# A change to a kernel

A Trainium2 kernel in Tile for eight cores. Each change is traced through the code before it is run; then its result is given, and at the end why.

## The reference

~~~python
import numpy as np
import jax
import jax.numpy as jnp
def _softmax(x, axis=-1):
    return jax.nn.softmax(x, axis=axis)
def _gelu(x):
    return jax.nn.gelu(x, approximate=True)
def _silu(x):
    return jax.nn.silu(x)
def _sigmoid(x):
    return jax.nn.sigmoid(x)
def _layernorm(x, axis=-1, eps=1e-5):
    m = jnp.mean(x, axis=axis, keepdims=True)
    v = jnp.var(x, axis=axis, keepdims=True)
    return (x - m) / jnp.sqrt(v + eps)
def _scatter_add(tgt, idx, src, axis=0):
    return tgt.at[idx].add(src)
def _segment_sum(src, seg, n):
    return jax.ops.segment_sum(src, seg, n)
kernel_name = 'mk_adj_resnorm_d2_adj_256_1b742d'
def setup_float32(seed: int = 0):
    np.random.seed(seed)
    _w = jnp.asarray
    def _rec_inputs():
        import jax
        import jax.numpy as jnp
        _gk = jax.random.key(0)
        x = -0.0005207 + 1.001 * jax.random.normal(jax.random.fold_in(_gk, 1), (8192, 256), jnp.float32)
        _a = jax.random.bernoulli(jax.random.fold_in(_gk, 2), 0.00390625, (8192, 8192))
        _af = _a.astype(jnp.float32)
        _af = _af * jax.random.uniform(jax.random.fold_in(_gk, 3), (8192, 8192), jnp.float32, 0.05, 0.999999)
        adj = _af
        return x, adj
    x, adj = _rec_inputs()
    def _L0_gnn_setup():
        import jax, jax.numpy as jnp
        import numpy as np
        N = 8192
        D = 256
        DENSITY = 0.02
        key = jax.random.key(0)
        k1, k2, k3, k4 = jax.random.split(key, 4)
        inputs = jax.random.normal(k1, (N, D), dtype=jnp.float32)
        vals = jax.random.uniform(k2, (N, N), dtype=jnp.float32, minval=0.1, maxval=1.0)
        mask = jax.random.uniform(k3, (N, N), dtype=jnp.float32) < DENSITY
        adj = jnp.where(mask, vals, 0.0)
        H_v = 0.1 * jax.random.normal(k4, (D, 1), dtype=jnp.float32)
        return {'inputs': inputs, 'adj': adj, 'H_v': H_v}
    _L0_gnn_all = _L0_gnn_setup()
    _L0_gnn_in = {k: v for k, v in _L0_gnn_all.items() if k in ('H_v', )}
    del _L0_gnn_all
    def _L1_gnn_setup():
        import jax, jax.numpy as jnp
        import numpy as np
        N = 8192
        D_IN = 256
        D_OUT = 256
        key = jax.random.key(0)
        k1, k2, k3 = jax.random.split(key, 3)
        x = jax.random.normal(k1, (N, D_IN), dtype=jnp.float32)
        adj = jax.random.uniform(k2, (N, N), dtype=jnp.float32)
        W = jax.random.normal(k3, (D_OUT, D_IN), dtype=jnp.float32) * (1.0 / np.sqrt(D_IN))
        return {'x': x, 'adj': adj, 'W': W}
    _L1_gnn_all = _L1_gnn_setup()
    _L1_gnn_in = {k: v for k, v in _L1_gnn_all.items() if k in ('W', )}
    del _L1_gnn_all
    return {
        "x": x,
        "adj": adj,
        "L0_gnn_H_v": _L0_gnn_in["H_v"],
        "L1_gnn_W": _L1_gnn_in["W"],
    }
def reference_float32(x, adj, L0_gnn_H_v, L1_gnn_W):
    import jax
    import jax.numpy as jnp
    def _L0_gnn_ref(inputs, adj, H_v):
        import jax, jax.numpy as jnp
        import numpy as np
        N = 8192
        D = 256
        DENSITY = 0.02
        scores = jnp.squeeze(inputs @ H_v, -1)
        mask = adj != 0.0
        logits = adj * scores[None, :]
        neg = jnp.asarray(jnp.finfo(logits.dtype).min, logits.dtype)
        logits = jnp.where(mask, logits, neg)
        m = jnp.max(logits, axis=1, keepdims=True)
        e = jnp.where(mask, jnp.exp(logits - m), 0.0)
        s = jnp.sum(e, axis=1, keepdims=True)
        weights = e / jnp.where(s > 0, s, 1.0)
        return weights @ inputs
    def _L1_gnn_ref(x, adj, W):
        import jax, jax.numpy as jnp
        import numpy as np
        N = 8192
        D_IN = 256
        D_OUT = 256
        A_hat = adj + jnp.eye(adj.shape[0], dtype=adj.dtype)
        d_inv_sqrt = jnp.sum(A_hat, axis=1) ** (-0.5)
        A_norm = d_inv_sqrt[:, None] * A_hat * d_inv_sqrt[None, :]
        support = x @ W.T
        out = A_norm @ support
        return jax.nn.relu(out)
    x = _layernorm(x + _L0_gnn_ref(x, adj, L0_gnn_H_v), axis=-1)
    x = _layernorm(x + _L1_gnn_ref(x, adj, L1_gnn_W), axis=-1)
    return x
_drawn_inputs = setup_float32
def setup_float32(seed=0):
    import zlib
    import numpy as np
    out = dict(_drawn_inputs(seed))
    spreads = {}
    factors = {}
    for name, (base, spread) in spreads.items():
        noise = np.random.default_rng([zlib.crc32(name.encode()), seed]).standard_normal(out[name].shape)
        drawn = base * np.exp(spread * noise) if base else spread * noise
        out[name] = jnp.asarray(drawn.astype(out[name].dtype))
    for name, factor in factors.items():
        out[name] = (out[name] * factor).astype(out[name].dtype)
    return out
def setup_inputs():
    return {k: jnp.asarray(v).astype(jnp.bfloat16) for k, v in setup_float32(0).items()}
def reference(**inputs):
    out = reference_float32(**{k: v.astype(jnp.float32) for k, v in inputs.items()})
    return jax.tree.map(lambda v: v.astype(jnp.bfloat16), out)
~~~

## The kernel

This version passes the check below.

~~~python
import contextlib
import concourse.bass as bass
from concourse import mybir
BF = mybir.dt.bfloat16
F32 = mybir.dt.float32
ALU = mybir.AluOpType
ACT = mybir.ActivationFunctionType
GROUPS = [list(range(8))]
ORDER = [(0, r) for r in range(8)] + [(1, r) for r in (5, 6, 7, 0, 1, 2, 3, 4)]
LAG = 4
WARM = {32: 4, 33: 6, 34: 6, 35: 4}
NE = 7
S_MAX = 20.0
SUM_MIN, SUM_MAX = 1e-20, 1e30
O_T = 0
O_OWN = O_T + 16 * 8192
O_Y0 = O_OWN + 4096
O_NAT = O_Y0 + 16512
O_X = O_NAT + 4 * 4096
O_E = O_X + 3 * 4128
O_M = O_E + NE * 2048
O_END = O_M + 3 * 4096
def input_shard_spec():
    return {"adj": (("core_a", "core_b", "hbm"), None)}
def kernel(tc, ins, outs):
    nc = tc.nc
    x, adj, hv, w = ins["x"], ins["adj"], ins["L0_gnn_H_v"], ins["L1_gnn_W"]
    out = outs[0]
    adj_v = adj[:, :].rearrange("(t a h) (r q k) -> h r q a t k", t=16, a=32, h=2, r=8, q=4)
    x_v = x[:, :].rearrange("(r q c b e) d -> r q b c (e d)", r=8, q=4, c=4, b=32, e=2)
    x_first = x[0:1024, :].rearrange("(q c b e) d -> c q b (e d)", q=4, c=4, b=32, e=2)
    out_v = out[:, :].rearrange("(r q c b e) d -> e c q b r d", r=8, q=4, c=4, b=32, e=2)
    with contextlib.ExitStack() as stack:
        stack.enter_context(tc.manual_schedule())
        mem = stack.enter_context(tc.tile_pool(name="mem", bufs=1))
        ps = stack.enter_context(tc.tile_pool(name="ps", bufs=4, space=bass.MemoryType.PSUM))
        at = [O_END]
        def small(shape, dt, name):
            size = 2 if dt == BF else 4
            for n in shape[1:]:
                size *= n
            t = mem.tile(shape, dt, name=name, offset=at[0])
            at[0] += (size + 31) // 32 * 32
            return t
        T = {}
        for n, hr in enumerate(ORDER):
            if n < 15:
                T[hr] = mem.tile([128, 4, 16, 32, 2], BF, name=f"T{n}", offset=O_T + 8192 * n)
        own = mem.tile([128, 4, 2, 256], BF, name="own", offset=O_OWN)
        wt = small([128, 2, 256], BF, "wt")
        ident = small([128, 128], BF, "ident")
        ones = small([128, 1], BF, "ones")
        mhalf = small([128, 4], F32, "mhalf")
        eps = small([128, 1], F32, "eps")
        warm = small([128, 1], F32, "warm")
        s0 = small([128, 8], F32, "s0")
        s0_c = small([128, 8], F32, "s0_c")
        s_c = small([128, 64], F32, "s_c")
        s_loc = small([128, 8], F32, "s_loc")
        s_all = small([128, 8, 8], F32, "s_all")
        hv_t = small([128, 2], BF, "hv_t")
        yl0 = small([128, 4, 258], BF, "yl0")
        dk = [small([128, 2, 4], F32, f"dk{h}") for h in range(2)]
        deg1 = small([128, 4], F32, "deg1")
        okl = small([128, 8], F32, "okl")
        ok_all = small([128, 8, 8], F32, "ok_all")
        okm = small([128, 2], F32, "okm")
        bad = small([128, 1], BF, "bad")
        flag = small([1, 1], mybir.dt.int32, "flag")
        hv_b = mem.tile([128, 256], BF, name="hv_b", offset=O_Y0)
        w_sb = mem.tile([128, 2, 256], BF, name="w_sb", offset=O_Y0 + 512)
        ots = [mem.tile([128, 4, 2, 128], BF, name=f"ot{b}", offset=O_Y0 + 1536 + 2048 * b) for b in range(2)]
        prods = [mem.tile([128, 256], F32, name=f"prod{k}", offset=O_Y0 + 5632 + 1024 * k) for k in range(8)]
        xbuf = [mem.tile([128, 4, 516], BF, name=f"xs{i}", offset=O_X + 4128 * i) for i in range(3)]
        def lhs(t, c, e, v):
            return t[:, c].rearrange("p (v u) a e -> p v e (u a)", v=4)[:, v, e]
        class Post:
            def __init__(self, h, acc, z, xt, yl, tag, extra_deg, rows, dk, n=""):
                self.rows, self.dk = rows, dk
                self.h, self.acc, self.z, self.xt, self.yl, self.tag, self.extra = h, acc, z, xt, yl, tag, extra_deg
                self.mv = small([128, 4, 2], F32, f"mv{h}{n}")
                self.pw = small([128, 2, 4], F32, f"pw{h}{n}")
                self.st = small([128, 4, 8], F32, f"st{h}{n}")
                self.pt, self.py = {}, {}
            def sums(self, v):
                acc, st, pw = self.acc[v], self.st, self.pw
                nc.vector.tensor_scalar(
                    out=st[:, v, 0:1], in0=acc[:, 0:1], scalar1=acc[:, 257:258], scalar2=1e-30, op0=ALU.add, op1=ALU.max
                )
                more = self.extra[:, v : v + 1] if self.extra is not None else 1.0
                nc.vector.tensor_scalar(
                    out=pw[:, v // 2, v % 2 : v % 2 + 1], in0=acc[:, 258:259], scalar1=more, scalar2=None, op0=ALU.add
                )
            def recip(self, p):
                for v in (2 * p, 2 * p + 1):
                    nc.vector.reciprocal(out=self.st[:, v, 1:2], in_=self.st[:, v, 0:1])
            def mix(self, v):
                nc.vector.scalar_tensor_tensor(
                    out=self.z[:, v, :], in0=self.acc[v][:, 1:257], scalar=self.st[:, v, 1:2],
                    in1=self.rows[:, v, self.h, :], op0=ALU.mult, op1=ALU.add,
                )
            def mix_act(self, v):
                nc.scalar.activation(
                    out=self.z[:, v, :], in_=self.acc[v][:, 1:257], func=ACT.Copy, scale=self.st[:, v, 1:2]
                )
            def mix_add(self, v):
                nc.gpsimd.tensor_tensor(
                    out=self.z[:, v, :], in0=self.z[:, v, :], in1=self.rows[:, v, self.h, :], op=ALU.add
                )
            def stats(self, v):
                nc.vector.bn_stats(out=self.st[:, v, 2:8], in_=self.z[:, v, :])
            def aggr(self, p):
                for v in (2 * p, 2 * p + 1):
                    nc.vector.bn_aggr(out=self.mv[:, v, :], in_=self.st[:, v, 2:8])
            def check(self):
                ok, total = okl[:, 4 * self.h : 4 * self.h + 4], self.st[:, :, 0]
                nc.vector.tensor_scalar(out=ok, in0=total, scalar1=SUM_MAX, scalar2=None, op0=ALU.is_le)
                nc.vector.scalar_tensor_tensor(out=ok, in0=total, scalar=SUM_MIN, in1=ok, op0=ALU.is_ge, op1=ALU.mult)
            def power(self, p):
                nc.vector.tensor_scalar(
                    out=self.pw[:, p, 2:4], in0=self.mv[:, 2 * p : 2 * p + 2, 1], scalar1=1e-5, scalar2=None, op0=ALU.add
                )
            def power_root(self, p):
                nc.gpsimd.tensor_tensor(out=self.dk[:, p], in0=self.pw[:, p], in1=mhalf[:], op=ALU.pow)
            def norm_act(self, v):
                st = self.st[:, v]
                nc.vector.scalar_tensor_tensor(
                    out=st[:, 2:3], in0=self.mv[:, v, 0:1], scalar=-1.0, in1=self.dk[:, v // 2, 2 + v % 2 : 3 + v % 2],
                    op0=ALU.mult, op1=ALU.mult,
                )
            def norm_act2(self, v):
                st = self.st[:, v]
                nc.scalar.activation(
                    out=self.rows[:, v, self.h, :], in_=self.z[:, v, :], func=ACT.Identity, bias=st[:, 2:3],
                    scale=self.dk[:, v // 2, 2 + v % 2 : 3 + v % 2],
                )
            def norm(self, v):
                nc.vector.tensor_scalar(
                    out=self.rows[:, v, self.h, :], in0=self.z[:, v, :], scalar1=self.mv[:, v, 0:1],
                    scalar2=self.dk[:, v // 2, 2 + v % 2 : 3 + v % 2], op0=ALU.subtract, op1=ALU.mult,
                )
            def flip(self, p):
                self.pt[p] = ps.tile([128, 2, 2, 128], BF, name=f"pt{self.h}", tag=self.tag)
                for j in range(2):
                    v = 2 * p + j
                    for ic in range(2):
                        nc.tensor.transpose(
                            self.pt[p][:, j, ic, :], self.rows[:, v, self.h, ic * 128 : ic * 128 + 128], ident[:]
                        )
            def copy(self, p, eng):
                src = self.pt[p][:].rearrange("p v i r -> p (v i r)")
                dst = self.xt[:, 2 * p : 2 * p + 2].rearrange("p v d -> p (v d)")
                if eng is nc.scalar:
                    nc.scalar.activation(out=dst, in_=src, func=ACT.Copy)
                else:
                    nc.vector.tensor_copy(out=dst, in_=src)
            def weigh(self, p):
                self.py[p] = ps.tile([128, 2, 256], F32, name=f"py{self.h}", tag=self.tag)
                for j in range(2):
                    for ic in range(2):
                        nc.tensor.matmul(
                            self.py[p][:, j, :], lhsT=self.xt[:, 2 * p + j, ic * 128 : ic * 128 + 128], rhs=wt[:, ic, :],
                            start=(j == 0 and ic == 0), stop=(j == 1 and ic == 1),
                        )
            def scale(self, v, eng):
                src, d = self.py[v // 2][:, v % 2, :], self.dk[:, v // 2, v % 2 : v % 2 + 1]
                if eng is nc.scalar:
                    nc.scalar.activation(out=self.yl[:, v, 0:256], in_=src, func=ACT.Copy, scale=d)
                else:
                    nc.vector.tensor_scalar(out=self.yl[:, v, 0:256], in0=src, scalar1=d, scalar2=None, op0=ALU.mult)
        nats = {}
        def load_nat(m):
            if m >= 32:
                return
            h, r = ORDER[m // 2]
            nat = mem.tile([128, 8, 256], BF, name="nat", tag="nat", bufs=4, offset=O_NAT)
            nats[m] = nat
            for q in range(4):
                nc.sync.dma_start(
                    out=nat[32 * q : 32 * q + 32], in_=adj_v[h, r, q, :, 8 * (m % 2) : 8 * (m % 2) + 8, :]
                )
        def flip_nat(m):
            if m >= 32:
                return
            hr, th = ORDER[m // 2], m % 2
            if hr not in T:
                T[hr] = mem.tile([128, 4, 16, 32, 2], BF, name="T15", offset=O_T + 8192 * 15)
            nc.vector.transpose(
                out=T[hr][:].rearrange("p c (v u) a e -> p c v u (a e)", v=4).bitcast(F32)[:, :, :, 2 * th : 2 * th + 2, :],
                in_=nats.pop(m)[:].bitcast(F32).rearrange("p (u v) (c b) -> p c v u b", u=2, c=4),
            )
        def load_x(n):
            if n in (8, 9, 10) or n >= 16:
                return
            for q in range(4):
                nc.sync.dma_start(out=xbuf[n % 3][32 * q : 32 * q + 32, :, 2:514], in_=x_v[ORDER[n][1], q])
        first_cm = tc.collective(replica_groups=GROUPS, shared_outs=[s_all[:]], sems=1)
        first_cc = first_cm.__enter__()
        nc.sync.dma_start(out=xbuf[0][:, 0, 2:514], in_=x_first[0])
        nc.gpsimd.dma_start(out=hv_b[:], in_=hv[:, :].rearrange("d o -> o d").to_broadcast([128, 256]))
        load_nat(0)
        load_nat(1)
        pid = nc.sync.partition_id()
        x_own_v = x[bass.ds(pid * 1024, 1024), :].rearrange("(q c b e) d -> q b c (e d)", q=4, c=4, b=32, e=2)
        own_f = own[:].rearrange("p c e d -> p c (e d)")
        for q in range(4):
            nc.sync.dma_start(out=own_f[32 * q : 32 * q + 32], in_=x_own_v[q])
        load_nat(2)
        load_nat(3)
        load_x(1)
        nc.vector.memset(ident[:], 1.0)
        nc.gpsimd.affine_select(
            out=ident[:], in_=ident[:], compare_op=ALU.is_equal, fill=0.0, base=0,
            pattern=[[-1, 128]], channel_multiplier=1,
        )
        nc.vector.memset(ones[:], 1.0)
        nc.vector.memset(mhalf[:], -0.5)
        nc.vector.memset(eps[:], 1e-5)
        nc.gpsimd.memset(yl0[:, :, 256:258], 1.0)
        for xb in xbuf:
            nc.gpsimd.memset(xb[:, :, 0:2], 1.0)
            nc.gpsimd.memset(xb[:, :, 514:516], 1.0)
        for c in range(1, 4):
            nc.gpsimd.dma_start(out=xbuf[0][:, c, 2:514], in_=x_first[c])
        nc.gpsimd.dma_start(out=hv_t[:], in_=hv[:, :].rearrange("(i p) o -> p (i o)", p=128))
        nc.scalar.activation(out=warm[:], in_=eps[:], func=ACT.Exp)
        def score0(c):
            for e in range(2):
                nc.vector.scalar_tensor_tensor(
                    out=prods[2 * c + e][:], in0=xbuf[0][:, c, 2 + 256 * e : 258 + 256 * e], scalar=1.0, in1=hv_b[:],
                    op0=ALU.mult, op1=ALU.mult, accum_out=s0[:, 2 * c + e : 2 * c + e + 1],
                )
            nc.vector.tensor_scalar(
                out=s0_c[:, 2 * c : 2 * c + 2], in0=s0[:, 2 * c : 2 * c + 2], scalar1=S_MAX, scalar2=-S_MAX,
                op0=ALU.min, op1=ALU.max,
            )
        def own_flip(half):
            po = ps.tile([128, 4, 2, 128], BF, name="po", tag="B")
            for j in range(4):
                c, e = 2 * half + j // 2, j % 2
                for ic in range(2):
                    nc.tensor.transpose(po[:, j, ic, :], own[:, c, e, ic * 128 : ic * 128 + 128], ident[:])
            return po
        def own_copy(half, po):
            nc.scalar.activation(
                out=ots[half][:].rearrange("p j i r -> p (j i r)"), in_=po[:].rearrange("p j i r -> p (j i r)"),
                func=ACT.Copy,
            )
        def own_score(pso, half):
            for j in range(4):
                for ic in range(2):
                    nc.tensor.matmul(
                        pso[:, 4 * half + j : 4 * half + j + 1], lhsT=ots[half][:, j, ic, :], rhs=hv_t[:, ic : ic + 1],
                        start=(half == 0 and j == 0 and ic == 0), stop=(half == 1 and j == 3 and ic == 1),
                    )
        def w_flip():
            for ic in range(2):
                pt = ps.tile([128, 256], BF, name="ptw", tag="B")
                for oc in range(2):
                    nc.tensor.transpose(pt[:, oc * 128 : oc * 128 + 128], w_sb[:, oc, ic * 128 : ic * 128 + 128], ident[:])
                nc.scalar.activation(out=wt[:, ic, :], in_=pt[:], func=ACT.Copy)
        E, M, accs = {}, {}, {}
        def mask(g, half):
            if g >= 16:
                return
            m_sb = mem.tile([128, 2, 1024], BF, name="m_sb", tag="m", bufs=3, offset=O_M)
            M[g, half] = m_sb
            nc.vector.tensor_scalar(
                out=m_sb[:].rearrange("p c f -> p (c f)"),
                in0=T[ORDER[g]][:, 2 * half : 2 * half + 2].rearrange("p c t a e -> p (c t a e)"),
                scalar1=0.0, scalar2=None, op0=ALU.not_equal,
            )
        def exps(i):
            g, c = i // 4, i % 4
            h, r = ORDER[g]
            e_sb = mem.tile([128, 16, 32, 2], BF, name="e_sb", tag="e", bufs=NE, offset=O_E)
            E[i] = e_sb
            ev = e_sb[:].rearrange("p t a e -> p (t a) e")
            tv = T[h, r][:, c].rearrange("p t a e -> p (t a) e")
            for e in range(2):
                k = 8 * r + 2 * c + e
                sc = s0_c[:, k : k + 1] if g == 0 else s_c[:, k : k + 1]
                nc.scalar.activation(out=ev[:, :, e], in_=tv[:, :, e], func=ACT.Exp, scale=sc)
        def clear(i):
            g, c = i // 4, i % 4
            ef = E[i][:].rearrange("p t a e -> p (t a e)")
            eng = nc.vector if c % 2 == 0 else nc.gpsimd
            eng.tensor_tensor(out=ef, in0=ef, in1=M[g, c // 2][:, c % 2, :], op=ALU.mult)
        def mms(i):
            g, c = i // 4, i % 4
            h, r = ORDER[g]
            if i % 32 == 0:
                accs[h] = [ps.tile([128, 512], F32, name=f"acc{h}{v}", tag="AB"[h]) for v in range(4)]
            accumulate(h, r, c, accs[h], xbuf[g % 3], E[i], i % 32 == 0, i % 32 == 31, h == 0)
        def accumulate(h, r, c, acc, xs, ex, begin, end, all_degs):
            for e in range(2):
                first, fresh, last = begin and e == 0, begin and e == 1, end and e == 1
                for v in range(4):
                    le = ex[:].rearrange("p (v u) a e -> p v e (u a)", v=4)[:, v, e]
                    nc.tensor.matmul(
                        acc[v][:, e : 257 if fresh else e + 257], lhsT=le,
                        rhs=xs[:, c, 1 + 257 * e : 258 + 257 * e - fresh], start=first, stop=False,
                    )
                    if fresh:
                        nc.tensor.matmul(acc[v][:, 257:258], lhsT=le, rhs=ones[:], start=False, stop=False)
                    if all_degs or e == 1:
                        nc.tensor.matmul(
                            acc[v][:, 258:259], lhsT=lhs(T[h, r], c, e, v), rhs=ones[:], start=False, stop=last,
                        )
        def keep_warm(n):
            for k in range(n):
                nc.tensor.matmul(
                    accs[1][k % 4][:, 260:512], lhsT=ident[:], rhs=wt[:, k % 2, 0:252], start=False, stop=False
                )
        box = {}
        pacc = {}
        def part1_h1(lo, hi):
            for idx in range(lo, hi):
                nc_, v = idx // 4, idx % 4
                g, c = 8 + nc_ // 4, nc_ % 4
                if v not in pacc:
                    pacc[v] = ps.tile([128, 512], F32, name=f"pacc{v}", tag="A")
                r = ORDER[g][1]
                nc.tensor.matmul(
                    pacc[v][:, 0:257], lhsT=lhs(T[1, r], c, 0, v), rhs=box["y0"][:, r, c, 0:257],
                    start=nc_ == 0, stop=nc_ == 31,
                )
        bacc = []
        def part1_h0(lo, hi):
            if lo == 0:
                for b in range(2):
                    pb = ps.tile([128, 2, 256], F32, name=f"bacc{b}", tag="A")
                    bacc.append(pb)
                    for j in range(2):
                        nc.tensor.matmul(pb[:, j, :], lhsT=ident[:], rhs=yl0[:, 2 * b + j, 0:256], start=j == 0, stop=False)
            for idx in range(lo, hi):
                rc, v = idx // 4, idx % 4
                r, c = rc // 4, rc % 4
                nc.tensor.matmul(
                    bacc[v // 2][:, v % 2, :], lhsT=lhs(T[0, r], c, 0, v), rhs=box["y0"][:, r, c, 0:256],
                    start=False, stop=(rc == 31 and v % 2 == 1),
                )
        bg = []
        def begin_post0():
            z0 = mem.tile([128, 4, 256], F32, name="z0", offset=O_T + 8192 * 15)
            xt0 = mem.tile([128, 4, 256], BF, name="xt0", offset=O_T + 8192 * 15 + 4096)
            p = box["p0"] = Post(0, accs[0], z0, xt0, yl0, "A", None, own, dk[0])
            bg.extend([
                lambda: p.sums(0),
                lambda: p.sums(1),
                lambda: p.recip(0),
                lambda: p.sums(2),
                lambda: p.sums(3),
                lambda: p.recip(1),
                lambda: p.mix(0),
                lambda: p.mix(1),
                lambda: p.stats(0),
                lambda: p.stats(1),
                lambda: p.aggr(0),
                lambda: p.power(0),
                lambda: p.power_root(0),
                lambda: p.check(),
                lambda: p.norm_act(0),
                lambda: p.norm_act(1),
                lambda: p.stats(2),
                lambda: p.stats(3),
                lambda: p.aggr(1),
                lambda: p.power(1),
                lambda: p.power_root(1),
                lambda: None,
                lambda: None,
                lambda: None,
                lambda: p.norm(2),
                lambda: p.norm(3),
            ])
        def run_bg(n):
            for _ in range(n):
                if bg:
                    bg.pop(0)()
        def open_y0():
            box["y0"] = mem.tile([128, 8, 4, 258], BF, name="y0", offset=O_Y0)
            box["cm"] = tc.collective(replica_groups=GROUPS, shared_outs=[box["y0"][:]], sems=1)
            box["cc"] = box["cm"].__enter__()
        def send_y0():
            cc, y0 = box["cc"], box["y0"]
            inc = cc.remote_dma_broadcast_einops(
                y0[:].rearrange("p r c d -> p r (c d)"), yl0[:].rearrange("p c d -> p (c d)"),
                remote_sem=cc.sems[0], repeat="R p f -> S p R f",
            )
            cc.wait_inc(cc.sems[0], inc, acquire=[y0[:]])
            box["cm"].__exit__(None, None, None)
        P0 = 32 + LAG
        PF = P0 + 7
        PY = PF + 11
        sched = {
            P0: [begin_post0],
            P0 + 3: [lambda: box["p0"].mix_act(2), lambda: box["p0"].mix_act(3)],
            P0 + 4: [lambda: box["p0"].mix_add(2), lambda: box["p0"].mix_add(3)],
            PF: [lambda: box["p0"].norm_act2(0), lambda: box["p0"].norm_act2(1), lambda: box["p0"].flip(0)],
            PF + 1: [open_y0, lambda: box["p0"].flip(1)],
            PF + 2: [lambda: box["p0"].copy(0, nc.scalar)],
            PF + 3: [lambda: box["p0"].copy(1, nc.scalar), lambda: box["p0"].weigh(0)],
            PF + 4: [lambda: box["p0"].weigh(1)],
            PF + 5: [lambda: box["p0"].scale(0, nc.scalar), lambda: box["p0"].scale(1, nc.scalar)],
            PF + 6: [lambda: box["p0"].scale(2, nc.scalar), lambda: box["p0"].scale(3, nc.scalar), send_y0],
        }
        late = {}
        fill = [0]
        def filler(i):
            if i < PY or fill[0] >= 128:
                return
            hi = min(128, 128 * (i - PY + 1) // (64 - PY))
            part1_h1(fill[0], hi)
            fill[0] = hi
        score0(0)
        flip_nat(0)
        score0(1)
        flip_nat(1)
        load_nat(4)
        load_nat(5)
        load_x(2)
        nc.sync.dma_start(out=w_sb[:], in_=w[:, :].rearrange("(oc o) i -> o oc i", o=128))
        mask(0, 0)
        score0(2)
        mm_done = []
        for i in range(64 + LAG):
            g, c = i // 4, i % 4
            for f in sched.get(i, ()):
                f()
            if i < 64:
                exps(i)
            if 0 < i <= 4:
                clear(i - 1)
            if i == 1:
                score0(3)
            if i < 64 and c % 2 == 0 and i > 0:
                m = 2 * (g + 1) + c // 2
                for n in (2, 3) if i == 2 else (m,):
                    flip_nat(n)
                    load_nat(n + 4)
                run_bg(1)
            if 4 < i <= 64:
                clear(i - 1)
                run_bg(1)
            if i < 64:
                if c == 1:
                    mask(g, 1)
                if c == 3:
                    mask(g + 1, 0)
            run_bg(2)
            if i == 1:
                po = [own_flip(0), own_flip(1)]
                for b in range(2):
                    own_copy(b, po[b])
            for u in range(len(mm_done), max(i - LAG, min(i - 2, 1)) + 1):
                mms(u)
                mm_done.append(u)
                if u in WARM:
                    keep_warm(WARM[u])
            if i == 2:
                pso = ps.tile([128, 8], F32, name="pso", tag="B")
                for b in range(2):
                    own_score(pso, b)
                nc.scalar.activation(out=s_loc[:], in_=pso[:], func=ACT.Copy)
                inc = first_cc.remote_dma_broadcast_einops(
                    s_all[:], s_loc[:], remote_sem=first_cc.sems[0], repeat="R p f -> S p R f"
                )
                first_cc.wait_inc(first_cc.sems[0], inc, acquire=[s_all[:]])
                first_cm.__exit__(None, None, None)
            if i == 3:
                nc.vector.tensor_scalar(
                    out=s_c[:], in0=s_all[:].rearrange("p r f -> p (r f)"), scalar1=S_MAX, scalar2=-S_MAX,
                    op0=ALU.min, op1=ALU.max,
                )
            if i == 8:
                w_flip()
            if i == 12:
                nc.vector.tensor_tensor(
                    out=prods[0][:, 0:64], in0=s_all[:].rearrange("p r f -> p (r f)"), in1=s_c[:], op=ALU.is_equal
                )
                nc.vector.tensor_reduce(out=okm[:, 0:1], in_=prods[0][:, 0:64], op=ALU.min, axis=mybir.AxisListType.X)
            if c == 3 and g >= 1:
                load_x(g + 2)
            filler(i)
            for f in late.get(i, ()):
                f()
            if i == 64:
                p1b = mem.tile([128, 4, 256], F32, name="p1b", offset=O_M + 8192)
                for v in range(4):
                    nc.vector.tensor_scalar(
                        out=deg1[:, v : v + 1], in0=pacc[v][:, 256:257], scalar1=1.0, scalar2=None, op0=ALU.add
                    )
                    nc.scalar.activation(out=p1b[:, v, :], in_=pacc[v][:, 0:256], func=ACT.Copy)
        z1 = mem.tile([128, 4, 256], F32, name="z1", offset=O_M)
        y1 = mem.tile([128, 8, 1024], BF, name="y1", offset=O_NAT)
        xt1 = mem.tile([128, 4, 256], BF, name="xt1", offset=O_X + 2 * 4128)
        yl1 = mem.tile([128, 4, 256], BF, name="yl1", offset=O_X + 2 * 4128 + 2048)
        p1a = mem.tile([128, 4, 256], F32, name="p1a", offset=O_M + 4096)
        y1h = y1[:].rearrange("p r (k f) -> p k r f", k=2)
        ylh = yl1[:].rearrange("p (k c) d -> p k (c d)", k=2)
        p = Post(1, accs[1], z1, xt1, yl1, "B", deg1, own, dk[1])
        for k in range(2):
            p.sums(2 * k)
            p.sums(2 * k + 1)
            p.recip(k)
            p.mix(2 * k)
            p.mix(2 * k + 1)
            p.stats(2 * k)
            p.stats(2 * k + 1)
            p.aggr(k)
            p.power(k)
            p.power_root(k)
        for v in range(4):
            p.norm(v)
        p.check()
        with tc.collective(replica_groups=GROUPS, shared_outs=[y1[:], ok_all[:]], sems=3) as cc:
            part1_h0(0, 42)
            for k in range(2):
                lo = (42, 66)[k]
                eng = (nc.scalar, nc.vector)[k]
                p.flip(k)
                part1_h0(lo, lo + 6)
                p.copy(k, eng)
                p.weigh(k)
                part1_h0(lo + 6, lo + 24)
                p.scale(2 * k, nc.scalar)
                p.scale(2 * k + 1, nc.vector)
                inc = cc.remote_dma_broadcast_einops(
                    y1h[:, k], ylh[:, k], remote_sem=cc.sems[k], repeat="R p f -> S p R f"
                )
                cc.wait_inc(cc.sems[k], inc, acquire=[y1h[:, k]])
            inc = cc.remote_dma_broadcast_einops(ok_all[:], okl[:], remote_sem=cc.sems[2], repeat="R p f -> S p R f")
            cc.wait_inc(cc.sems[2], inc, acquire=[ok_all[:]])
            part1_h0(90, 128)
        for v in range(4):
            nc.scalar.activation(
                out=p1b[:, v, :], in_=p1b[:, v, :], func=ACT.Copy, scale=dk[1][:, v // 2, v % 2 : v % 2 + 1]
            )
        for v in range(4):
            nc.scalar.activation(
                out=p1a[:, v, :], in_=bacc[v // 2][:, v % 2, :], func=ACT.Copy,
                scale=dk[0][:, v // 2, v % 2 : v % 2 + 1],
            )
        nc.scalar.activation(out=warm[:], in_=eps[:], func=ACT.Sqrt)
        yv1 = y1[:].rearrange("p r (c d) -> p r c d", c=4)
        o_st = at[0]
        at[0] += 3 * 64
        where = [O_Y0 + 4096 * k for k in range(4)] + [O_E + 4096 * k for k in range(3)] + [O_X + 4128]
        oas = [mem.tile([128, 8, 256], BF, name=f"oa{k}", offset=o) for k, o in enumerate(where)]
        with tc.collective(replica_groups=GROUPS, shared_outs=[o[:] for o in oas], sems=11) as cc:
            for blk in range(8):
                hh, v = blk // 4, blk % 4
                pf = ps.tile([128, 256], F32, name="pf", tag="AB"[blk % 2])
                if hh == 1:
                    nc.tensor.matmul(pf[:], lhsT=ident[:], rhs=yl1[:, v, :], start=True, stop=False)
                for n, (c, r) in enumerate((c, r) for c in range(4) for r in range(8)):
                    nc.tensor.matmul(
                        pf[:], lhsT=lhs(T[hh, r], c, 1, v), rhs=yv1[:, r, c, :], start=(hh == 0 and n == 0), stop=n == 31
                    )
                if blk == 3:
                    nc.vector.tensor_reduce(
                        out=okm[:, 1:2], in_=ok_all[:].rearrange("p r f -> p (r f)"), op=ALU.min, axis=mybir.AxisListType.X
                    )
                    nc.vector.tensor_tensor(out=okm[:, 0:1], in0=okm[:, 0:1], in1=okm[:, 1:2], op=ALU.min)
                    nc.vector.tensor_scalar(out=bad[:], in0=okm[:, 0:1], scalar1=1.0, scalar2=None, op0=ALU.is_lt)
                if blk == 4:
                    total = ps.tile([1, 1], F32, name="total", tag="B")
                    nc.tensor.matmul(total[:], lhsT=bad[:], rhs=ones[:], start=True, stop=True)
                    nc.vector.tensor_copy(out=flag[:], in_=total[:])
                if blk == 7:
                    taken = nc.values_load(flag[0:1, 0:1], min_val=0, max_val=128)
                st = mem.tile([128, 16], F32, name="stf", tag="stf", bufs=3, offset=o_st)
                z = mem.tile([128, 256], F32, name="zf", tag="zf", bufs=2, offset=O_M)
                ob = mem.tile([128, 256], BF, name="ob", tag="ob", bufs=4, offset=O_M + 2048)
                nc.vector.scalar_tensor_tensor(
                    out=z[:], in0=pf[:], scalar=dk[hh][:, v // 2, v % 2 : v % 2 + 1], in1=(p1a, p1b)[hh][:, v, :],
                    op0=ALU.mult, op1=ALU.add,
                )
                nc.vector.scalar_tensor_tensor(
                    out=z[:], in0=z[:], scalar=0.0, in1=own[:, v, hh, :], op0=ALU.max, op1=ALU.add
                )
                nc.vector.bn_stats(out=st[:, 4:10], in_=z[:])
                nc.vector.bn_aggr(out=st[:, 10:12], in_=st[:, 4:10])
                nc.scalar.activation(out=st[:, 3:4], in_=st[:, 11:12], func=ACT.Sqrt, bias=eps[:, 0:1])
                nc.vector.reciprocal(out=st[:, 13:14], in_=st[:, 3:4])
                nc.vector.tensor_scalar(
                    out=ob[:], in0=z[:], scalar1=st[:, 10:11], scalar2=st[:, 13:14], op0=ALU.subtract, op1=ALU.mult
                )
                parts = [slice(0, 128)] if blk < 7 else [slice(32 * q, 32 * q + 32) for q in range(4)]
                for k, part in enumerate(parts):
                    sem = cc.sems[blk + k]
                    inc = cc.remote_dma_broadcast_einops(
                        oas[blk][part], ob[part], remote_sem=sem, repeat="R p f -> S p R f"
                    )
                    cc.wait_inc(sem, inc, acquire=[oas[blk][part]])
                for q in range(4):
                    nc.sync.dma_start(out=out_v[hh, v, q], in_=oas[blk][32 * q : 32 * q + 32])
        with tc.If(taken > 0):
            fo = [O_OWN]
            def ft(shape, dt, name, bufs=1):
                size = 2 if dt == BF else 4
                for n in shape[1:]:
                    size *= n
                size = (size + 31) // 32 * 32
                o = fo[0]
                fo[0] += size * bufs
                assert fo[0] <= O_END
                return [mem.tile(shape, dt, name=f"{name}{k}", offset=o + size * k) for k in range(bufs)]
            (rows,) = ft([128, 4, 2, 256], BF, "f_rows")
            yls = ft([128, 4, 256], BF, "f_yl", 2)
            first_free = fo[0]
            fdk = [small([128, 2, 4], F32, f"f_dk{h}") for h in range(2)]
            fpid = nc.sync.partition_id()
            f_own = x[bass.ds(fpid * 1024, 1024), :].rearrange("(q c b e) d -> q b c (e d)", q=4, c=4, b=32, e=2)
            for q in range(4):
                nc.sync.dma_start(out=rows[32 * q : 32 * q + 32].rearrange("p c e d -> p c (e d)"), in_=f_own[q])
            fx = ft([128, 4, 516], BF, "f_x", 2)
            for xb in fx:
                nc.gpsimd.memset(xb[:, :, 0:2], 1.0)
                nc.gpsimd.memset(xb[:, :, 514:516], 1.0)
            lg = ft([128, 512, 2], F32, "f_lg", 2)
            pen = ft([128, 512, 2], F32, "f_pen", 2)
            (mx,) = ft([128, 512, 2], F32, "f_mx")
            m1, m2 = ft([128, 512], F32, "f_m", 2)
            (mq,) = ft([128, 4, 16], F32, "f_mq")
            (mr,) = ft([128, 16], F32, "f_mr")
            fe = ft([128, 16, 32, 2], BF, "f_e", 2)
            fz, = ft([128, 4, 256], F32, "f_z")
            fxt, = ft([128, 4, 256], BF, "f_xt")
            def logits(h, r, c):
                k = 8 * r + 2 * c
                t = T[h, r][:, c].rearrange("p t a e -> p (t a) e")
                lt, pt = lg[c % 2], pen[c % 2]
                sc = s_all[:].rearrange("p r f -> p (r f)")[:, None, k : k + 2].to_broadcast([128, 512, 2])
                nc.vector.tensor_tensor(out=lt[:], in0=t, in1=sc, op=ALU.mult)
                nc.vector.tensor_scalar(out=pt[:], in0=t, scalar1=0.0, scalar2=-1e30, op0=ALU.is_equal, op1=ALU.mult)
                nc.vector.tensor_tensor(out=lt[:], in0=lt[:], in1=pt[:], op=ALU.add)
                return t, lt
            for h in range(2):
                nc.vector.memset(mx[:], -1e30)
                for r in range(8):
                    for c in range(4):
                        _, lt = logits(h, r, c)
                        nc.vector.tensor_tensor(out=mx[:], in0=mx[:], in1=lt[:], op=ALU.max)
                nc.vector.tensor_tensor(out=m1[:], in0=mx[:, :, 0], in1=mx[:, :, 1], op=ALU.max)
                nc.vector.transpose(out=m2[:], in_=m1[:])
                nc.vector.tensor_reduce(
                    out=mr[:], in_=m2[:].rearrange("p (k b) -> p k b", b=32), op=ALU.max, axis=mybir.AxisListType.X
                )
                for q in range(4):
                    for src in range(4):
                        nc.sync.dma_start(out=mq[32 * q : 32 * q + 32, src, :], in_=mr[32 * src : 32 * src + 32, :])
                nc.vector.tensor_reduce(
                    out=mr[:], in_=mq[:].rearrange("p s k -> p k s"), op=ALU.max, axis=mybir.AxisListType.X
                )
                nc.vector.tensor_copy(
                    out=m2[:].rearrange("p (k b) -> p k b", b=32), in_=mr[:][:, :, None].to_broadcast([128, 16, 32])
                )
                nc.vector.transpose(out=m1[:], in_=m2[:])
                facc = [ps.tile([128, 512], F32, name=f"f_acc{h}{v}", tag="A") for v in range(4)]
                for r in range(8):
                    xs = fx[r % 2]
                    for q in range(4):
                        nc.sync.dma_start(out=xs[32 * q : 32 * q + 32, :, 2:514], in_=x_v[r, q])
                    for c in range(4):
                        t, lt = logits(h, r, c)
                        nc.vector.tensor_tensor(
                            out=lt[:], in0=lt[:], in1=m1[:][:, :, None].to_broadcast([128, 512, 2]), op=ALU.subtract
                        )
                        nc.scalar.activation(out=lt[:], in_=lt[:], func=ACT.Exp)
                        ef = fe[c % 2]
                        nc.vector.scalar_tensor_tensor(
                            out=ef[:].rearrange("p t a e -> p (t a) e"), in0=t, scalar=0.0, in1=lt[:],
                            op0=ALU.not_equal, op1=ALU.mult,
                        )
                        accumulate(h, r, c, facc, xs, ef, r == 0 and c == 0, r == 7 and c == 3, True)
                fp = Post(h, facc, fz, fxt, yls[h], "B", None, rows, fdk[h], "f")
                for k in range(2):
                    fp.sums(2 * k)
                    fp.sums(2 * k + 1)
                    fp.recip(k)
                    for v in (2 * k, 2 * k + 1):
                        fp.mix(v)
                        fp.stats(v)
                    fp.aggr(k)
                    fp.power(k)
                    fp.power_root(k)
                    fp.norm(2 * k)
                    fp.norm(2 * k + 1)
                    fp.flip(k)
                    fp.copy(k, nc.vector)
                    fp.weigh(k)
                    fp.scale(2 * k, nc.vector)
                    fp.scale(2 * k + 1, nc.vector)
            fo[0] = first_free
            fy = ft([128, 8, 1024], BF, "f_y", 2)
            (foa,) = ft([128, 8, 256], BF, "f_oa")
            (fz2,) = ft([128, 256], F32, "f_z2")
            (fob,) = ft([128, 256], BF, "f_ob")
            (fst,) = ft([128, 16], F32, "f_st")
            for e in range(2):
                with tc.collective(replica_groups=GROUPS, shared_outs=[fy[e][:]], sems=1) as cc:
                    inc = cc.remote_dma_broadcast_einops(
                        fy[e][:], yls[e][:].rearrange("p c d -> p (c d)"), remote_sem=cc.sems[0], repeat="R p f -> S p R f"
                    )
                    cc.wait_inc(cc.sems[0], inc, acquire=[fy[e][:]])
            for blk in range(8):
                hh, v = blk // 4, blk % 4
                pf = ps.tile([128, 256], F32, name="f_pf", tag="AB"[blk % 2])
                nc.tensor.matmul(pf[:], lhsT=ident[:], rhs=yls[hh][:, v, :], start=True, stop=False)
                for n in range(64):
                    e, r, c = n % 2, n // 8, n // 2 % 4
                    nc.tensor.matmul(
                        pf[:], lhsT=lhs(T[hh, r], c, e, v), rhs=fy[e][:, r, 256 * c : 256 * c + 256],
                        start=False, stop=n == 63,
                    )
                nc.vector.tensor_scalar(
                    out=fz2[:], in0=pf[:], scalar1=fdk[hh][:, v // 2, v % 2 : v % 2 + 1], scalar2=0.0,
                    op0=ALU.mult, op1=ALU.max,
                )
                nc.vector.tensor_tensor(out=fz2[:], in0=fz2[:], in1=rows[:, v, hh, :], op=ALU.add)
                nc.vector.bn_stats(out=fst[:, 4:10], in_=fz2[:])
                nc.vector.bn_aggr(out=fst[:, 10:12], in_=fst[:, 4:10])
                nc.scalar.activation(out=fst[:, 3:4], in_=fst[:, 11:12], func=ACT.Sqrt, bias=eps[:, 0:1])
                nc.vector.reciprocal(out=fst[:, 13:14], in_=fst[:, 3:4])
                nc.vector.tensor_scalar(
                    out=fob[:], in0=fz2[:], scalar1=fst[:, 10:11], scalar2=fst[:, 13:14], op0=ALU.subtract, op1=ALU.mult
                )
                with tc.collective(replica_groups=GROUPS, shared_outs=[foa[:]], sems=1) as cc:
                    inc = cc.remote_dma_broadcast_einops(foa[:], fob[:], remote_sem=cc.sems[0], repeat="R p f -> S p R f")
                    cc.wait_inc(cc.sems[0], inc, acquire=[foa[:]])
                for q in range(4):
                    nc.sync.dma_start(out=out_v[hh, v, q], in_=foa[32 * q : 32 * q + 32])
~~~

## The check

Each version is built for the chip and then run in the instruction-level simulator with its race detector on. The run must end, and the outputs must be finite and agree with the reference within bounds. A version can fail by a data race, a semaphore race, a deadlock, NaN or inf, wrong values, a read of memory that it has not written, or a refusal by the build. The simulator fills memory that was never written with NaN and refuses most reads of bytes that still belong to an earlier tile. Tile gives a tile its slot at its first write; tiles of one tag take their slots in the order in which the code first writes them, while other ready work may be reordered; a deadlock over slots is found when the kernel is built.

## Change 1, to the kernel above

~~~diff
--- before.py
+++ after.py
@@ -6,10 +6,11 @@
 ALU = mybir.AluOpType
 ACT = mybir.ActivationFunctionType
 GROUPS = [list(range(8))]
-ORDER = [(0, r) for r in range(8)] + [(1, r) for r in (5, 6, 7, 0, 1, 2, 3, 4)]
+ORDER = [(0, r) for r in range(8)] + [(1, r) for r in (4, 5, 6, 7, 0, 1, 2, 3)]
 LAG = 4
 WARM = {32: 4, 33: 6, 34: 6, 35: 4}
 NE = 7
+NK = 2
 S_MAX = 20.0
 SUM_MIN, SUM_MAX = 1e-20, 1e30
 O_T = 0
@@ -27,6 +28,7 @@
     x, adj, hv, w = ins["x"], ins["adj"], ins["L0_gnn_H_v"], ins["L1_gnn_W"]
     out = outs[0]
     adj_v = adj[:, :].rearrange("(t a h) (r q k) -> h r q a t k", t=16, a=32, h=2, r=8, q=4)
+    adj_rows = adj[:, :].rearrange("(u v a h) j -> h v u a j", u=4, v=4, a=32, h=2)
     x_v = x[:, :].rearrange("(r q c b e) d -> r q b c (e d)", r=8, q=4, c=4, b=32, e=2)
     x_first = x[0:1024, :].rearrange("(q c b e) d -> c q b (e d)", q=4, c=4, b=32, e=2)
     out_v = out[:, :].rearrange("(r q c b e) d -> e c q b r d", r=8, q=4, c=4, b=32, e=2)
@@ -61,6 +63,7 @@
         hv_t = small([128, 2], BF, "hv_t")
         yl0 = small([128, 4, 258], BF, "yl0")
         dk = [small([128, 2, 4], F32, f"dk{h}") for h in range(2)]
+        dsum = small([128, 4, NK], F32, "dsum")
         deg1 = small([128, 4], F32, "deg1")
         okl = small([128, 8], F32, "okl")
         ok_all = small([128, 8, 8], F32, "ok_all")
@@ -170,7 +173,17 @@
                     nc.vector.tensor_scalar(out=self.yl[:, v, 0:256], in0=src, scalar1=d, scalar2=None, op0=ALU.mult)
         nats = {}
         def load_nat(m):
+            if m >= 32 + 4 * NK:
+                return
             if m >= 32:
+                piece = mem.tile([128, 1024, 2], BF, name="piece", tag="nat", bufs=4, offset=O_NAT)
+                nats[m] = piece
+                v, k = (m - 32) % 4, (m - 32) // 4
+                for u in range(4):
+                    nc.sync.dma_start(
+                        out=piece[32 * u : 32 * u + 32].rearrange("p f e -> p (f e)"),
+                        in_=adj_rows[1, v, u, :, 2048 * k : 2048 * k + 2048],
+                    )
                 return
             h, r = ORDER[m // 2]
             nat = mem.tile([128, 8, 256], BF, name="nat", tag="nat", bufs=4, offset=O_NAT)
@@ -286,6 +299,12 @@
             ef = E[i][:].rearrange("p t a e -> p (t a e)")
             eng = nc.vector if c % 2 == 0 else nc.gpsimd
             eng.tensor_tensor(out=ef, in0=ef, in1=M[g, c // 2][:, c % 2, :], op=ALU.mult)
+        def degrees(j):
+            piece = nats.pop(32 + j)
+            nc.scalar.activation(
+                out=piece[:, :, 1], in_=piece[:, :, 1], func=ACT.Copy, accum_out=dsum[:, j % 4, j // 4 : j // 4 + 1]
+            )
+            load_nat(36 + j)
         def mms(i):
             g, c = i // 4, i % 4
             h, r = ORDER[g]
@@ -299,11 +318,12 @@
                     le = ex[:].rearrange("p (v u) a e -> p v e (u a)", v=4)[:, v, e]
                     nc.tensor.matmul(
                         acc[v][:, e : 257 if fresh else e + 257], lhsT=le,
-                        rhs=xs[:, c, 1 + 257 * e : 258 + 257 * e - fresh], start=first, stop=False,
+                        rhs=xs[:, c, 1 + 257 * e : 258 + 257 * e - fresh], start=first,
+                        stop=last and not all_degs,
                     )
                     if fresh:
                         nc.tensor.matmul(acc[v][:, 257:258], lhsT=le, rhs=ones[:], start=False, stop=False)
-                    if all_degs or e == 1:
+                    if all_degs or (e == 1 and r >= 2 * NK):
                         nc.tensor.matmul(
                             acc[v][:, 258:259], lhsT=lhs(T[h, r], c, e, v), rhs=ones[:], start=False, stop=last,
                         )
@@ -405,6 +425,8 @@
             PF + 6: [lambda: box["p0"].scale(2, nc.scalar), lambda: box["p0"].scale(3, nc.scalar), send_y0],
         }
         late = {}
+        DEG_AT = {58 + j: [j] for j in range(6)}
+        DEG_AT[64] = [6, 7]
         fill = [0]
         def filler(i):
             if i < PY or fill[0] >= 128:
@@ -482,13 +504,17 @@
             if c == 3 and g >= 1:
                 load_x(g + 2)
             filler(i)
+            for j in DEG_AT.get(i, ()):
+                degrees(j)
             for f in late.get(i, ()):
                 f()
             if i == 64:
                 p1b = mem.tile([128, 4, 256], F32, name="p1b", offset=O_M + 8192)
+                nc.vector.tensor_reduce(out=deg1[:], in_=dsum[:], op=ALU.add, axis=mybir.AxisListType.X)
                 for v in range(4):
                     nc.vector.tensor_scalar(
-                        out=deg1[:, v : v + 1], in0=pacc[v][:, 256:257], scalar1=1.0, scalar2=None, op0=ALU.add
+                        out=deg1[:, v : v + 1], in0=pacc[v][:, 256:257], scalar1=deg1[:, v : v + 1], scalar2=1.0,
+                        op0=ALU.add, op1=ALU.add,
                     )
                     nc.scalar.activation(out=p1b[:, v, :], in_=pacc[v][:, 0:256], func=ACT.Copy)
         z1 = mem.tile([128, 4, 256], F32, name="z1", offset=O_M)
~~~

### Trace

1. The hunks, in order.
 - `ORDER`: the second half becomes r = 4, 5, 6, 7, 0, 1, 2, 3. `NK = 2` is new.
 - `adj_rows`: a new DRAM view of adj.
 - `dsum`: a new small tile [128, 4, 2] F32.
 - `load_nat`: m = 32..39 load a `piece` under tag "nat" (4 slots of 4096 bytes).
 - `degrees(j)`: a new scalar-engine copy with `accum_out` into `dsum`, followed by `load_nat(36 + j)`.
 - `accumulate`: `stop` moves for h = 1, and the column-258 matmul is limited to `r >= 2 * NK`.
 - `DEG_AT`: i = 58..63 run j = 0..5, and i = 64 runs j = 6, 7.
 - `deg1`: now a reduce of `dsum`, plus the PSUM column and 1.0.

2. Do the pieces cover the degree columns that were dropped? Column 256 of `pacc` still counts e = 0 for every r. Column 258 of `accs[1]` counts e = 1 for r = 4..7. The pieces are `2048 * k : 2048 * k + 2048` with k = 0, 1, so columns 0..4095, that is r = 0..3, and `piece[:, :, 1]` takes the odd ones. The three parts are disjoint and complete.

3. Do the rows match? `flip_nat` places t = 8*th + 4*u + v at stored position (v, 2*th + u), and `lhs` reads out (u a) for a fixed v. Output partition 32u + a is therefore row (u v a h) with u outermost. `adj_rows[1, v, u]` fills partitions 32u..32u+31 with those same rows. For m = 32 + j, v = j % 4 and k = j // 4 in both the loader and `dsum[:, j % 4, j // 4 : ...]`. The indices agree.

4. PSUM bits of `accs[1][v]`. At i = 32 the new r is 4, so e = 0 starts the bank with columns 0..256. At e = 1, columns 1..256 accumulate, 257 is written fresh, and 258 is written because 4 >= 4. Its bit is clear after `start`, so by the Trainium skill's PSUM page it overwrites. It then accumulates through i = 47. From i = 48 on (r = 0..3) it is skipped. At i = 63 r = 3, so the e = 1 main matmul carries `stop`. `keep_warm` stays in 260..511. Column 258 is written before `sums` reads it.

5. The "nat" slots. Normal calls load 32 at i = 52, 33 at 54, 34 at 56 and 35 at 58. `degrees(0)` at 58 loads 36, and `degrees(1)` at 59 loads 37. At i = 60 the loop has m = 32: `flip_nat(32)` returns, but `load_nat(36)` now passes the guard and loads 36 a second time. At i = 62 it loads 37 again. Can this block? The first copy of 36 has no reader, so its only accessors are its four DMAs and its slot comes back when they finish; the second copy can follow it there. Tiles 34 and 35 are read at 60 and 61 by the scalar engine, which needs nothing from the second copy. `degrees(4)` at 62 pops the second 36 and `degrees(5)` at 63 pops the second 37, both fully loaded with the same data. `load_nat(40)` and above return at once. The duplication is waste, and the printed lines show no cycle.

6. Operands and space. A piece is 1024*2*2 = 4096 bytes, exactly a slot. Each load is a [32, 2048] copy on both sides. O_END is 207072. The small tiles, `dsum` included, sum to 4640; three `Post` objects add 576, `o_st` 192 and `fdk` 64, giving 5472. The total is 212544 against about 208 KiB = 212992, so it fits. `tensor_reduce` over [128, 4, 2] gives [128, 4], all eight columns having been written by i = 64 before the reduce. The tensor_scalar has one PSUM tensor input and an SBUF pointer scalar, which is legal.

7. What else depends on `ORDER`? T keys, `s_c` indices (`k = 8 * r + 2 * c + e`) and `part1_h1` all go through r. T15 now belongs to (1, 3) and is allocated at m = 30 by the same rule. x is different: `load_x` contains `if n in (8, 9, 10) or n >= 16: return`, which the diff leaves alone. Does the resident x still match?

8. By hand: n = 5 puts r = 5 in `xbuf[2]`, n = 6 puts r = 6 in `xbuf[0]`, and n = 7 puts r = 7 in `xbuf[1]`. The groups g = 8, 9, 10 read `xbuf[g % 3]`, that is buffers 2, 0 and 1, holding r = 5, 6, 7. The old order gave exactly 5, 6, 7 there, so the skip was a reuse. The new order gives 4, 5, 6. Hence `mms(32..35)` multiplies exp weights of columns in r = 4 with x rows of r = 5, g = 9 pairs r = 5 with x of r = 6, and g = 10 pairs r = 6 with x of r = 7.

9. Is there a later repair? `load_x(11)` runs at i = 39 and brings r = 7 into `xbuf[2]`; g = 11 then reads r = 7 correctly, and n = 12..15 load r = 0..3 correctly. Nothing reloads r = 4, 5 or 6 for g = 8..10. The x rows of r = 7 are used twice and those of r = 4 not at all for h = 1.

10. How large is the error? Three of eight column blocks, on average 3/8 of each row's neighbours, bring unrelated x rows into the weighted sum of every h = 1 row. Columns 0 and 257 (the ones) keep the normalising sum right, so all values stay finite and `check` sees ordinary totals; `taken` stays 0 and the fallback is not entered. A row has about 32 neighbours and softmax scores spread beyond unit size, so the sum shifts by an appreciable fraction of a unit before the layernorm. That reaches half the output rows directly through `own[:, v, 1, :]`, far beyond bf16 rounding.

11. Weighing: the degree split, its PSUM bits and the slots close. The stale x blocks occur on every schedule, and they are initialised, ordered reads of live tiles, so neither the race detector nor the memory checks would object. The forecast is a run that ends with finite, wrong rows for h = 1.

Verdict before the run: it gives wrong values (chance of passing: 3 in 100).

### Result

The version gave wrong values.

~~~text
AssertionError: relative error 1.710635e-01 > 2e-2
assert 0.17106347482533754 < 0.02
~~~

## Trying a fix

Step 8 found the fault behind relative error 0.171 against 2e-2: with the new `ORDER`, groups 8, 9 and 10 read stale `xbuf` contents. The repair must put r = 5, 6, 7 there again. Placing r = 4 fourth keeps the skipped loads and still runs every `r >= 2 * NK` first.

~~~diff
--- before.py
+++ after.py
@@ -7,5 +7,5 @@
 ACT = mybir.ActivationFunctionType
 GROUPS = [list(range(8))]
-ORDER = [(0, r) for r in range(8)] + [(1, r) for r in (4, 5, 6, 7, 0, 1, 2, 3)]
+ORDER = [(0, r) for r in range(8)] + [(1, r) for r in (5, 6, 7, 4, 0, 1, 2, 3)]
 LAG = 4
 WARM = {32: 4, 33: 6, 34: 6, 35: 4}
~~~

Groups 8, 9 and 10 now pair r = 5, 6, 7 with the same rows of x, and `load_x(11)` brings r = 4 for group 11. Column 258 still starts at i = 32 and ends at i = 47, and i = 63 still has r = 3, so `stop` is unchanged. No space or slot count moves. The remaining risk is a wrong degree sum that the larger error hid; the recount of rows and odd columns speaks against it. Chance of passing: 88 in 100.

The patched version was refused by the build.

~~~text
(StreamTranspose: I-210)Source Kernel "test_kernel:timed_kernel"File "kernel.py",line 201 [INTERNAL_ERROR] [NCC_IXCG824] StreamTranspose src pattern num_elem must be 1 - Please open a support ticket at https:/issues/new. You may also be able to obtain more information using the 'XLA_IR_DEBUG' and 'XLA_HLO_DEBUG' environment variables.
~~~

### A second try, on top of the first

The new message is a refusal by the build, with no numerical result, so it neither confirms nor refutes the first cause. It names line 201, which by the diff's hunk counts is the `nc.vector.transpose(` in `flip_nat`. The source view there, `p (u v) (c b) -> p c v u b`, has four free dims after the bitcast: c of step 32, v of step 128, u of step 512 and b of step 1. No neighbouring pair merges. The output's u and b do merge, so it has three. Likely the refused `num_elem` is that of the source's extra dim, since the message names no dim. Neither change 1 nor the first patch touches these lines, and the printed code does not show why the refusal appears only now. The repair must give the same 32x32 blocks through a shorter pattern: one transpose per u leaves c, v and b on both sides.

~~~diff
--- before.py
+++ after.py
@@ -199,8 +199,8 @@
             if hr not in T:
                 T[hr] = mem.tile([128, 4, 16, 32, 2], BF, name="T15", offset=O_T + 8192 * 15)
-            nc.vector.transpose(
-                out=T[hr][:].rearrange("p c (v u) a e -> p c v u (a e)", v=4).bitcast(F32)[:, :, :, 2 * th : 2 * th + 2, :],
-                in_=nats.pop(m)[:].bitcast(F32).rearrange("p (u v) (c b) -> p c v u b", u=2, c=4),
-            )
+            dst = T[hr][:].rearrange("p c (v u) a e -> p c v u (a e)", v=4).bitcast(F32)
+            src = nats.pop(m)[:].bitcast(F32).rearrange("p (u v) (c b) -> p c v u b", u=2, c=4)
+            for u in range(2):
+                nc.vector.transpose(out=dst[:, :, :, 2 * th + u, :], in_=src[:, :, :, u, :])
         def load_x(n):
             if n in (8, 9, 10) or n >= 16:
~~~

Each call moves half of the 32x32 blocks, with u taken at the same place on both sides, so T receives the same bytes. Readers of T and the next load into the nat slot wait for both calls, and no tile is added. The risk is that the refusal rests on something other than the fourth free dim, because the old view passed in the first kernel. The degree sum also remains unproven, which together leaves moderate confidence. Chance of passing: 66 in 100.

The patched version passed the check.

The patched version passes the simulator's check; it was not run on a chip. Both edits together cure the wrong values, adding no wait, and keep the degree split; each `flip_nat` call now issues two transposes in place of one. No run tested the split alone. The first kernel passed with the unsplit view, so no run proves why it was refused. "so it has three" is false: the output's c and v merge too, leaving two.

## Why change 1 failed

The skip in `load_x` is right only if groups 8, 9, 10 want the blocks that groups 5, 6, 7 left in the same buffers. The passing kernel kept that match between the two halves of `ORDER`. A chip would compute the same wrong product; not run.

The second fault is a refusal by the build. The four-dim source view passed in the first kernel and was refused once the order was mended. Taking one u per call ended the refusal, but a general limit of three free dims does not follow, and the printed code does not settle what triggered it.

The trace in hindsight. The forecast of wrong values was right, and by the real cause: steps 7 and 8 decided it.

Step 6 is false in "three `Post` objects add 576". There are four: `p0`, `p`, and `fp` for each h in the fallback. Each takes 32 + 32 + 128 = 192 bytes, 768 in all, so the extras sum to 5664 rather than "5472" and the end is 212736 rather than "212544". That is still below about 208 KiB, so the conclusion holds.

The patched version keeps the second loads of 36 and 37 and passes, so they cause no deadlock or refused read. The build's refusal came only with the first patch, which the trace does not cover.

To carry over. When a change permutes a processing order, check every load that is skipped by loop index: work out which block each rotating buffer still holds and compare it with the block that the new order expects there.
